# A change to a kernel

A Trainium2 kernel in raw Bass. Each change is traced through the code before it is run; then its result is given, and at the end why.

## The kernel

This version passes the check below. Parts that the changes do not touch are left out, as marked.

~~~python
from contextlib import ExitStack
import concourse.bass as bass
from concourse import mybir
ALU = mybir.AluOpType
ACT = mybir.ActivationFunctionType
F32 = mybir.dt.float32
BF16 = mybir.dt.bfloat16
I32 = mybir.dt.int32
AX_X = mybir.AxisListType.X
P = 128
SRC_BITS = 14
LO_BITS = 7
BIG = float(2.0 ** 100)
# ... lines 14 to 17 left out
def center(v, link, agg, bias, squares, col, blocks):
    _, _, width = agg.shape
    link(v.tensor_tensor(agg, agg, bias[:, :].unsqueeze(1).broadcast_to([P, blocks, width]), ALU.add))
# ... lines 21 to 45 left out
            link(v.tensor_tensor(cmpb[:, :, 0:j], sj.broadcast_to([P, blocks, j]), score[:, :, 0:j], ALU.is_gt))
            link(v.tensor_tensor(order[:, :, 0:j], order[:, :, 0:j], cmpb[:, :, 0:j], ALU.add))
    link(v.tensor_reduce(col[:, 0, :], score[:, :, :], AX_X, ALU.max))
    return v.tensor_tensor(cmpb[:, :, :], score[:, :, :],
                           col[:, 0, :].unsqueeze(2).broadcast_to([P, blocks, exp]), ALU.subtract)
def share_gates(v, link, order, gexp, col, gate, blocks):
    exp = order.shape[2]
    link(v.scalar_tensor_tensor(out=gexp[:, :, :], in0=order[:, :, :], scalar=1.5, in1=gexp[:, :, :],
                                op0=ALU.is_lt, op1=ALU.mult))
    link(v.tensor_reduce(col[:, 1, :], gexp[:, :, :], AX_X, ALU.add))
    link(v.reciprocal(col[:, 5, :], col[:, 1, :]))
    return v.tensor_tensor(gate, gexp[:, :, :], col[:, 5, :].unsqueeze(2).broadcast_to([P, blocks, exp]), ALU.mult)
def adj_ffn_kernel(nc, x, adj, item_feat, W_item, b_item, W_user, b_user, W_gat, att_src, att_dst, b_gat,
                   ln_gamma, ln_beta, W1, b1, W2, b2, edge_index, out):
    N, D = x.shape
    NI = item_feat.shape[0]
    E = edge_index.shape[1]
    HEADS, EXP = att_src.shape
    HE = HEADS * EXP
    FF = W1.shape[2]
    ROW = HE + 2 * HEADS
    BATCH = 512
    NB = -(-N // BATCH)
    GR = BATCH // 32
    LAST_ROWS = N - (NB - 1) * BATCH
    LAST_COLS = -(-LAST_ROWS // 32) * 32
# ... lines 72 to 78 stand in the diff
    LW = max(LOADS) * 32
    CHUNKS = LOADS
    assert sum(CHUNKS) == KT
    COFF = [sum(CHUNKS[:c]) for c in range(len(CHUNKS))]
    NCH = len(CHUNKS)
    PER = NCH // NLD
# ... lines 85 to 91 stand in the diff
    VC = 2 * VH
    UC = 480
    NBLK = NB * BATCH // P
    TPB = 6
    CAP = TPB * P
    HG = 8
    PARTS = 3
    TRI = 3
    NTRI = BATCH // P * TPB // TRI
    ROWS_AS = NTRI * PARTS * HEADS
    TINY = float(2.0 ** -126)
    OUT_OF_LIST = 131072
    EMPTY = 200 << SRC_BITS
    HIST_FROM = 11
    HIST_N = 22
    NSIDE = 3
    SIDE_LAG = 2
    HIST_LAST = VC // HG - (NB - 1 - HIST_FROM) * HIST_N
    BASE_AFTER = 6
    PAIRS = NBLK // 2
    SHARE = 4096
    MOST = 2000
    ROUND = float(3 * 2 ** 22)
    assert NBLK % 2 == 0 and MOST + UC < SHARE and MOST > CAP
    assert VC % (2 * HG) == 0 and HIST_N % 2 == 0 and HIST_LAST > 0
    lists = nc.dram_tensor("edge_lists", [NBLK * CAP, 1], I32).ap()
    lanes_dram = nc.dram_tensor("edge_lanes", [NBLK, CAP], BF16).ap()
    with ExitStack() as ctx:
# ... lines 120 to 126 left out
        iota_lane = sb("iota_lane", [P, P], BF16)
        lane_col = sb("lane_col", [P, 1])
        iota_blk = sb("iota_blk", [P, NBLK])
        part_sel = sb("part_sel", [ROWS_AS, NTRI, HEADS, P], BF16)
        onesb = sb("onesb", [PARTS, P], BF16)
        clamp_count = sb("clamp_count", [P, NBLK])
        left_count = sb("left_count", [P, 1], I32)
        source = sb("source", [P, NBLK * TPB], I32)
        pass_one = ctx.enter_context(ExitStack())
        def hsb(name, shape, dt=F32):
            return pass_one.enter_context(nc.sbuf_tensor(name, shape, dt))
        slot = hsb("slot", [P, UC], I32)
        pay = hsb("pay", [P, UC], I32)
        w_userT = hsb("w_userT", [P, P])
        w_rows = hsb("w_rows", [P, ROW])
        bias_user = hsb("bias_user", [P, 1])
        h_items = hsb("h_items", [P, KT, D])
        h_rest = hsb("h_rest", [RES, D])
        prep = ctx.enter_context(ExitStack())
        def psb(name, shape, dt=F32):
            return prep.enter_context(nc.sbuf_tensor(name, shape, dt))
        def psem(name):
            return prep.enter_context(nc.semaphore(name))
        edge_x = psb("edge_x", [P, HC], I32)
        edge_y = psb("edge_y", [P, HC], I32)
        bufA = psb("bufA", [P, HC], I32)
# ... lines 153 to 160 stand in the diff
        side_lane = psb("side_lane", [P, NSIDE, HG, P], BF16)
# ... lines 162 to 168 stand in the diff
        both = psb("both", [P, PAIRS])
        hist_ps = prep.enter_context(nc.psum_tensor("hist_ps", [NBLK, P], F32))
        base_ps = prep.enter_context(nc.psum_tensor("base_ps", [P, NBLK], F32))
        s_ld = psem("edges_loaded")
        s_free = psem("edge_buffers_free")
        s_ldy = psem("second_destinations_loaded")
        s_ldx = psem("second_sources_loaded")
        s_const = psem("constants_ready")
        s_prep = psem("prep_step")
        s_hot = psem("onehots_ready")
        s_side = psem("lane_sides_ready")
        s_cum = psem("running_counts_read")
        s_step = psem("counts_parted")
        s_clamp = psem("counts_turned")
        s_hist = psem("onehots_used")
        s_z = psem("histogram_cleared")
        s_tot = psem("totals_ready")
        s_base = psem("bases_ready")
        s_left = psem("leftover_ready")
        s_leftp = psem("leftover_summed")
        s_slot = psem("slots_ready")
        e_halves = edge_index.rearrange("a (p h c) -> a h p c", p=P, h=2)
        def prep_steps(dve, v):
            n = [0]
            def step(ins, width=0):
                n[0] += 1
                ins.then_inc(s_prep, 1)
                yield 0.1 + width / 960.0
                dve.wait_ge(s_prep, n[0])
            def compact(key, shift, length, spare, marks, kept):
                for bit in compact_stages(length):
                    nxt = 2 * bit
                    last = nxt >= length
                    m = min(length - bit, kept) if last else length - bit
                    yield from step(v.tensor_scalar(marks[:, bit:bit + m], shift[:, bit:bit + m], bit, None,
                                                    ALU.bitwise_and), m / 2)
                    if not last:
                        yield from step(v.scalar_tensor_tensor(out=spare[:, nxt:length], in0=marks[:, nxt:length],
                                                               scalar=0.0, in1=shift[:, nxt:length],
                                                               op0=ALU.is_equal, op1=ALU.mult), length - nxt)
                        if length - bit > nxt:
                            yield from step(v.copy_predicated(spare[:, nxt:length - bit], marks[:, nxt + bit:length],
                                                              shift[:, nxt + bit:length]), length - nxt - bit)
                    yield from step(v.copy_predicated(key[:, 0:m], marks[:, bit:bit + m], key[:, bit:bit + m]), m)
                    spare, shift = shift, spare
            invalid, holes = bufA[:, :].bitcast(F32), bufB[:, :].bitcast(F32)
            for h, (code, src) in enumerate(((edge_x, edge_y), (edge_y, edge_x))):
# ... lines 216 to 219 left out
                yield from step(v.tensor_scalar(invalid, code[:, :], float(N), None, ALU.is_ge), HC / 2)
                yield from step(v.tensor_tensor_scan(holes, invalid, invalid, 0.0, ALU.add, ALU.max), HC)
                yield from step(v.scalar_tensor_tensor(out=bufC[:, :], in0=invalid, scalar=0.0, in1=holes,
                                                       op0=ALU.is_equal, op1=ALU.mult), HC)
                yield from step(v.tensor_scalar(nval[:, h:h + 1], holes[:, HC - 1:HC], -1.0, float(HC),
                                                ALU.mult, ALU.add))
                yield from step(v.tensor_scalar(code[:, :], code[:, :], SRC_BITS, None, ALU.logical_shift_left), HC / 2)
                if h == 1:
                    dve.wait_ge(s_ldx, 16)
                yield from step(v.tensor_scalar(src[:, :], src[:, :], float(N - 1), None, ALU.min), HC / 2)
                yield from step(v.tensor_tensor(code[:, :], code[:, :], src[:, :], ALU.bitwise_or), HC)
                if h == 0:
                    v.nop().then_inc(s_free, 1)
                yield from compact(code[:, :], bufC[:, :], HC, bufB[:, :], bufA[:, :], VH)
                yield from step(v.tensor_copy(valid[:, h * VH:(h + 1) * VH], code[:, 0:VH]), VH / 2)
                if h == 0:
                    v.nop().then_inc(s_free, 1)
            dve.wait_ge(s_const, 1)
            dst_i, work, live_i, clamped_i, loose_i = (t[:, 0:VC] for t in (bufA, bufB, bufC, edge_x, edge_y))
            live, clamped, loose = live_i.bitcast(F32), clamped_i.bitcast(F32), loose_i.bitcast(F32)
            for h in range(2):
                yield from step(v.tensor_scalar(live[:, h * VH:(h + 1) * VH], iota_col[:, :], nval[:, h:h + 1], None,
                                                ALU.is_lt), VH / 2)
            yield from step(v.tensor_scalar(work, valid[:, :], (1 << SRC_BITS) - 1, None, ALU.bitwise_and), VC / 2)
            yield from step(v.scalar_tensor_tensor(out=clamped, in0=work, scalar=float(N - 1), in1=live,
                                                   op0=ALU.is_ge, op1=ALU.mult), VC)
            yield from step(v.scalar_tensor_tensor(out=loose, in0=work, scalar=float(N - 1), in1=live,
                                                   op0=ALU.is_lt, op1=ALU.mult), VC)
# ... lines 248 to 272 stand in the diff
            yield from step(v.tensor_scalar(c[6], c[6], float(NBLK - 1), None, ALU.min), UC / 2)
            yield from step(v.tensor_scalar(live2, iota_col[:, 0:UC], nval[:, 2:3], None, ALU.is_lt), UC / 2)
            yield from step(v.scalar_tensor_tensor(out=blk_of, in0=live2, scalar=float(P), in1=c[6],
                                                   op0=ALU.mult, op1=ALU.add), UC)
            yield from step(v.tensor_scalar(keep, blk_of, float(P + PAIRS), None, ALU.is_ge), UC / 2)
            yield from step(v.scalar_tensor_tensor(out=pair_of, in0=keep, scalar=float(-PAIRS), in1=blk_of,
                                                   op0=ALU.mult, op1=ALU.add), UC)
            yield from step(v.tensor_scalar(share, keep, 1.0 / SHARE - 1.0, 1.0, ALU.mult, ALU.add), UC / 2)
            yield from step(v.memset(rank, 0.0), UC / 2)
            first, second = tot[:, 0:PAIRS], tot[:, PAIRS:NBLK]
            for b in range(PAIRS):
                yield from step(v.scalar_tensor_tensor(out=same, in0=pair_of, scalar=iota_blk[:, b:b + 1], in1=share,
                                                       op0=ALU.is_equal, op1=ALU.mult,
                                                       accum_out=both[:, b:b + 1]), UC)
            yield from step(v.tensor_scalar(first, both[:, :], ROUND, None, ALU.add))
            yield from step(v.tensor_scalar(first, first, -ROUND, None, ALU.add))
            yield from step(v.tensor_tensor(second, both[:, :], first, ALU.subtract))
            yield from step(v.tensor_scalar(second, second, float(SHARE), None, ALU.mult))
            v.nop().then_inc(s_tot, 1)
            yield "bases"
            dve.wait_ge(s_base, 1)
            yield from step(v.tensor_scalar(base[:, :], base_ps[:, :], float(MOST), None, ALU.min))
            yield from step(v.scalar_tensor_tensor(out=both[:, :], in0=base[:, PAIRS:NBLK], scalar=1.0 / SHARE,
                                                   in1=base[:, 0:PAIRS], op0=ALU.mult, op1=ALU.add))
            for b in range(PAIRS):
                yield from step(v.scalar_tensor_tensor(out=same, in0=pair_of, scalar=iota_blk[:, b:b + 1], in1=share,
                                                       op0=ALU.is_equal, op1=ALU.mult), UC)
                yield from step(v.tensor_tensor_scan(count, same, same, both[:, b:b + 1], ALU.add, ALU.max), UC)
                yield from step(v.copy_predicated(rank, same.bitcast(I32), count), UC)
            yield from step(v.tensor_scalar(same, rank, -0.305, ROUND, ALU.add, ALU.add), UC / 2)
            yield from step(v.tensor_scalar(same, same, -ROUND, None, ALU.add), UC / 2)
            yield from step(v.tensor_tensor(rank, rank, same, ALU.subtract), UC)
            yield from step(v.scalar_tensor_tensor(out=rank, in0=rank, scalar=float(SHARE), in1=same,
                                                   op0=ALU.mult, op1=ALU.subtract), UC)
            yield from step(v.tensor_tensor(rank, rank, keep, ALU.mult), UC)
            yield from step(v.tensor_tensor(rank, rank, same, ALU.add), UC)
            yield from step(v.scalar_tensor_tensor(out=keep, in0=rank, scalar=float(CAP), in1=live2,
                                                   op0=ALU.is_le, op1=ALU.mult), UC)
            yield from step(v.tensor_tensor_scan(count, live2, keep, 0.0, ALU.add, ALU.subtract), UC)
            yield from step(v.scalar_tensor_tensor(out=same, in0=blk_of, scalar=float(CAP), in1=rank,
                                                   op0=ALU.mult, op1=ALU.add), UC)
            yield from step(v.tensor_scalar(same, same, float(-(P * CAP + 1 + OUT_OF_LIST)), None, ALU.add), UC / 2)
            yield from step(v.tensor_tensor(same, same, keep, ALU.mult), UC)
            yield from step(v.tensor_scalar(slot[:, :], same, float(OUT_OF_LIST), None, ALU.add), UC / 2)
            v.nop().then_inc(s_slot, 1)
            yield from step(v.tensor_scalar(nval[:, 0:2], nval[:, 0:2], float(-VH), 0.0, ALU.add, ALU.max))
            yield from step(v.tensor_scalar(nval[:, 2:3], nval[:, 2:3], float(-UC), 0.0, ALU.add, ALU.max))
            yield from step(v.tensor_reduce(nval[:, 3:4], nval[:, 0:3], AX_X, ALU.add))
            yield from step(v.tensor_tensor(nval[:, 4:5], nval[:, 3:4], count[:, UC - 1:UC], ALU.add))
# ... lines 322 to 332 left out
        with setup:
# ... lines 334 to 347 left out
            empties = ssb("empties", [P, NBLK * TPB], I32)
# ... lines 349 to 363 left out
            def _(sp):
                sp.dma_start(edge_x[:, :], e_halves[1, 0]).then_inc(s_ld, 16)
                sp.dma_start(edge_y[:, :], e_halves[0, 0]).then_inc(s_ld, 16)
# ... lines 367 to 382 left out
            def _(pool):
# ... lines 384 to 414 left out
                pool.dma_start(edge_y[:, :], e_halves[1, 1]).then_inc(s_ldy, 16)
# ... lines 416 to 495 left out
        table = nc.dram_tensor("node_table", [NB * BATCH, ROW], F32).ap()
        one = ExitStack()
        with one:
            def osb(name, shape, dt=F32):
                return one.enter_context(nc.sbuf_tensor(name, shape, dt))
            def sem(name):
                return one.enter_context(nc.semaphore(name))
            osb("raw_starts_here", [P, 24])
            raw = osb("raw", [P, NRAW, GR * LW])
            turned = osb("turned", [P, NT, GR * CW])
            raw_rest = osb("raw_rest", [32, GR, 32])
            turned_rest = osb("turned_rest", [32, GR, 32])
            list_rows = bufA[0:NBLK, 0:CAP]
            lane_rows = bufB[0:NBLK, 0:CAP // 2].bitcast(BF16)
            xt = osb("xt", [P, 2, 4, D])
            u = osb("u", [P, 4, D])
            uT = osb("uT", [P, BATCH])
            rT = osb("rT", [P, BATCH])
            x1 = osb("x1", [P, 2, 4, D])
            y = osb("y", [P, 4, D])
            yT = osb("yT", [P, BATCH])
            rows = osb("rows", [P, 2, 4, ROW])
            ignored = osb("ignored", [P, 2, 4, D], BF16)
            eps_col = osb("eps_col", [P, 1])
            total = osb("total", [P, 2, 4])
            minus = osb("minus", [P, 2, 4])
            spread = osb("spread", [P, 2, 4])
# ... lines 523 to 530 stand in the diff
            y_ps = one.enter_context(nc.psum_tensor("y_ps", [P, 4, P], F32))
            row_ps = one.enter_context(nc.psum_tensor("row_ps", [P, 4, ROW], F32))
            s_raw = [sem(f"adj_loaded{k}") for k in range(NRAW)]
            s_turn = sem("adj_turned")
            s_mm = sem("chunk_multiplied")
            s_rawr = sem("rest_loaded")
            s_turnr = sem("rest_turned")
            s_mmr = sem("rest_multiplied")
            s_x = [sem(f"x_loaded{k}") for k in range(2)]
            s_sum = sem("row_sums_ready")
            s_mean = sem("means_ready")
            s_sq = sem("square_sums_ready")
            s_dev = sem("deviations_ready")
            s_inv = sem("inverses_ready")
            s_u = sem("u_ready")
            s_ut = sem("u_turned")
            s_utc = sem("uT_copied")
            s_wu = sem("batch_multiplied")
            s_relu = sem("relu_done")
            s_rt = sem("r_turned")
            s_x1 = sem("x1_ready")
            s_y = sem("y_ready")
            s_yt = sem("y_turned")
            s_ytc = sem("yT_copied")
            s_row = sem("rows_projected")
            s_rowc = sem("rows_copied")
# ... lines 557 to 582 left out
            def half(i, par):
                return i // 2 if isinstance(i, int) else (i - par) // 2
            def turned_before(i, c):
                return i * NCH + (c - NRAW + 1) * PER
# ... lines 587 to 595 left out
            def load_span(eng, i, c, quads):
                nb = LOADS[c]
                wait_alone(eng, s_turn, turned_before(i, c))
                for q in quads:
                    c0 = QW * q + 32 * LOFF[c]
                    load_rows(eng, i, raw[32 * q:32 * q + 32, c % NRAW, 0:GR * 32 * nb].rearrange(
                        "p (g w) -> p g w", g=GR), slice(c0, c0 + 32 * nb), s_raw[c % NRAW])
            block = one.enter_context(nc.Block())
            @block.gpsimd
            def _(pool):
                pool.wait_ge(s_free, 2)
                pool.dma_start(edge_x[:, :], e_halves[0, 1]).then_inc(s_ldx, 16)
                pool.wait_ge(s_slot, 1)
                for j in range(UC):
# ... lines 610 to 612 left out
                pool.wait_ge(s_scat, 16 * UC)
# ... lines 614 to 620 left out
            def _(sp):
                def body(i, par):
# ... lines 623 to 625 left out
                    def rows_of(t, n, i):
                        at = i * BATCH
                        return t[at:at + n, :] if isinstance(at, int) else t[bass.ds(at, n), :]
# ... lines 629 to 632 left out
                    sp.dma_start(xt[:, par, 0:whole_x, :],
                                 rows_of(x, whole_x * P, i).rearrange("(t p) f -> p t f", p=P)).then_inc(s_x[par], 16)
                    if over_x:
                        sp.dma_start(xt[0:over_x, par, whole_x, :], x[u0 + whole_x * P:u0 + n_rows, :]
                                     ).then_inc(s_x[par], 16)
                    wait_alone(sp, s_turnr, i)
                    load_rows(sp, i, raw_rest[:, :, 0:RES], slice(KT * P, NI), s_rawr)
                    for c in range(NLD):
# ... lines 641 to 643 left out
            def _(pe):
                def histogram(g0, n, c):
                    for idx in range(c * n // NCH, (c + 1) * n // NCH):
                        pe.wait_ge(s_hot, g0 + idx + 1)
                        pe.wait_ge(s_side, g0 + idx + 1)
                        for j in range(HG):
# ... lines 650 to 652 left out
                        mm.then_inc(s_hist, 1)
                def turn_r(i):
                    pe.wait_ge(s_relu, i)
                    wait(pe, s_x1, i - 1)
                    for k in range(4):
                        mm = nc.tensor.transpose(r_ps[:, k, :], rT[:, k * P:(k + 1) * P], ident[:, :])
                    mm.then_inc(s_rt, 1)
                def turn_y(i):
                    pe.wait_ge(s_y, i)
                    wait(pe, s_ytc, i - 1)
                    for k in range(4):
                        mm = nc.tensor.transpose(y_ps[:, k, :], y[:, k, :], ident[:, :])
                    mm.then_inc(s_yt, 1)
                def project(i):
                    pe.wait_ge(s_ytc, i)
                    wait(pe, s_rowc, i - 1)
                    for k in range(4):
                        mm = nc.tensor.matmul(row_ps[:, k, :], yT[:, k * P:(k + 1) * P], w_rows[:, :],
                                              start=(k == 0), stop=True, skip_group_check=True)
                    mm.then_inc(s_row, 1)
                def body(i, par, hist=None):
                    first = isinstance(i, int) and i == 0
                    cols = LAST_COLS if isinstance(i, int) and i == NB - 1 else BATCH
                    wait(pe, s_relu, i - 1)
                    pe.wait_ge(s_turnr, i + 1)
                    nc.tensor.matmul(acc[par][:, 0:cols], h_rest[:, :], turned_rest[0:RES, 0:cols // 32, :], start=True, stop=False,
# ... lines 679 to 685 stand in the diff
                        mm.then_inc(s_mm, 1)
                        if hist is not None:
                            histogram(*hist, c)
                        if c == 2 and not first:
                            turn_r(i)
                        if c == 5:
                            pe.wait_ge(s_u, i + 1)
                            wait(pe, s_utc, i)
# ... lines 694 to 702 stand in the diff
                                     skip_group_check=True).then_inc(s_wu, 1)
                def tail(i, par):
                    turn_r(i)
                    turn_y(i)
                    project(i)
                for i in range(3):
                    body(i, i % 2)
                with pe.Fori(0, (BASE_AFTER - 2) // 2) as k:
                    body(k * 2 + 3, 1)
                    body(k * 2 + 4, 0)
                pe.wait_ge(s_tot, 1)
                nc.tensor.matmul(base_ps[:, :], tri[:, :], tot[:, :], start=True, stop=True).then_inc(s_base, 1)
                with pe.Fori(0, (HIST_FROM - 1 - BASE_AFTER) // 2) as k:
                    body(k * 2 + BASE_AFTER + 1, 1)
                    body(k * 2 + BASE_AFTER + 2, 0)
                pe.wait_ge(s_z, 1)
                nc.tensor.matmul(hist_ps[:, :], hot_blk[:, 0, 0, :], side_lane[:, 0, 0, :], start=True, stop=False,
                                 skip_group_check=True).then_inc(s_hist, 2)
                for i in range(HIST_FROM, NB):
                    body(i, i % 2, ((i - HIST_FROM) * HIST_N, HIST_N if i < NB - 1 else HIST_LAST))
                pe.wait_ge(s_left, 1)
                nc.tensor.matmul(base_ps[:, 0:1], ones[:, :], nval[:, 4:5], start=True, stop=True).then_inc(s_leftp, 1)
                tail(NB, 0)
                pe.wait_ge(s_step, 2)
                nc.tensor.transpose(base_ps[:, :], stepped[:, :], ident[0:NBLK, 0:NBLK]).then_inc(s_clamp, 1)
            @block.scalar
            def _(act):
                def relu(i, par):
                    act.wait_ge(s_wu, i)
                    wait(act, s_rt, i - 1)
                    nc.scalar.activation(rT[:, :], acc[par][:, :], ACT.Relu, bias=bias_user[:, 0:1]).then_inc(s_relu, 1)
                def deviate(src, which, value):
# ... lines 735 to 742 left out
                    for k in range(4):
                        ins = nc.scalar.activation(ignored[:, 1, k, :], src[:, k, :], ACT.Square,
                                                   bias=minus[:, which, k:k + 1],
# ... lines 746 to 748 left out
                    nc.scalar.activation(dev[:, which, :], spread[:, which, :], ACT.Sqrt, bias=eps_col[:, :],
                                         scale=1.0 / D).then_inc(s_dev, 1)
                def normalize(dst, src, which, value):
                    act.wait_ge(s_inv, value)
                    for k in range(4):
                        ins = nc.scalar.activation(dst[:, k, :], src[:, k, :], ACT.Identity,
                                                   bias=shift[:, which, k:k + 1], scale=rdev[:, which, k:k + 1])
                    return ins
                def turn_out(i):
                    act.wait_ge(s_yt, i)
                    wait(act, s_row, i - 1)
                    wait(act, s_ytst, (i - 1) * 16)
                    nc.scalar.activation(yT[:, :], y_ps[:, :, :], ACT.Copy).then_inc(s_ytc, 1)
                    act.wait_ge(s_ytc, i)
                    act.dma_start(yT_dram[i - 1] if isinstance(i, int) else
                                  yT_dram[bass.ds(i - 1, 1)].rearrange("a p c -> p (a c)"), yT[:, :]).then_inc(s_ytst, 16)
                def rows_out(i, par):
                    act.wait_ge(s_row, i)
                    wait(act, s_rowst[par], half(i - 1, par) * 16)
                    nc.scalar.activation(rows[:, par, :, :], row_ps[:, :, :], ACT.Copy).then_inc(s_rowc, 1)
                    act.wait_ge(s_rowc, i)
                    act.dma_start(dram_rows(table, i), rows[:, par, :, :]).then_inc(s_rowst[par], 16)
                def dram_rows(t, i):
                    at = (i - 1) * BATCH
                    r = t[at:at + BATCH, :] if isinstance(at, int) else t[bass.ds(at, BATCH), :]
                    return r.rearrange("(t p) f -> p t f", p=P)
                def sides(i, c):
                    if c < 0:
                        i, c = i - 1, c + NCH
                    if not isinstance(i, int) or i < HIST_FROM:
                        return
                    g0, n = (i - HIST_FROM) * HIST_N, HIST_N if i < NB - 1 else HIST_LAST
                    for g in range(g0 + c * n // NCH, g0 + (c + 1) * n // NCH):
# ... lines 782 to 788 stand in the diff
                    sides(i, c - SIDE_LAG)
                def body(i, par):
                    first = isinstance(i, int) and i == 0
                    if first:
                        act.wait_ge(s_zero, 1)
                    for c in range(0, 3):
                        load(i, c)
                    act.wait_ge(s_x[par], half(i, par) * 16 + 16 + (16 if isinstance(i, int) and i == NB - 1 else 0))
                    deviate(xt[:, par, :, :], 0, 1 if first else i * 2)
                    for c in range(3, 5):
                        load(i, c)
                    if not first:
                        relu(i, 1 - par)
                    load(i, 5)
                    normalize(u, xt[:, par, :, :], 0, 1 if first else i * 2).then_inc(s_u, 1)
                    for c in range(6, 9):
                        load(i, c)
                    act.wait_ge(s_ut, i + 1)
                    wait(act, s_wu, i)
                    nc.scalar.activation(uT[:, :], u_ps[:, :, :], ACT.Copy).then_inc(s_utc, 1)
                    load(i, 9)
# ... lines 810 to 825 stand in the diff
                def tail(i, par):
                    for c in range(SIDE_LAG):
                        sides(i, c - SIDE_LAG)
                    relu(i, 1)
                    act.wait_ge(s_x1, i)
                    deviate(x1[:, 1, :, :], 1, i * 2)
                    normalize(y, x1[:, 1, :, :], 1, i * 2).then_inc(s_y, 1)
                    act.dma_start(dram_rows(x1_dram, i), x1[:, 1, :, :]).then_inc(s_x1st[1], 16)
                    turn_out(i)
                    rows_out(i, 1)
                    for k in range(2):
                        act.wait_ge(s_x1st[k], NB // 2 * 16)
                        act.wait_ge(s_rowst[k], NB // 2 * 16)
                    act.wait_ge(s_ytst, NB * 16)
                for i in range(3):
                    body(i, i % 2)
                with act.Fori(0, (HIST_FROM - 3) // 2) as k:
                    body(k * 2 + 3, 1)
                    body(k * 2 + 4, 0)
                act.wait_ge(s_z, 1)
                for i in range(HIST_FROM, NB):
                    body(i, i % 2)
                tail(NB, 0)
            @block.vector
            def _(dve):
                v = nc.vector
                at = [0, 0]
                def link(ins):
                    at[1] += 1
                    ins.then_inc(s_dve, 1)
                    dve.wait_ge(s_dve, at[0] + at[1])
# ... lines 857 to 861 left out
                def add_x(i, par):
                    dve.wait_ge(s_rt, i)
                    wait(dve, s_x1st[par], half(i - 1, par) * 16)
                    dve.wait_ge(s_x[par], half(i - 1, par) * 16 + 16 + (16 if isinstance(i, int) and i == NB else 0))
                    v.tensor_tensor(x1[:, par, :, :], r_ps[:, :, :], xt[:, par, :, :], ALU.add).then_inc(s_x1, 1)
                def onehots(g0, n, c):
                    for idx in range(c * n // NCH, (c + 1) * n // NCH):
                        dve.wait_ge(s_hist, g0 + idx + 1 if not isinstance(g0 + idx, int) or g0 + idx else 2)
                        for j in range(HG):
                            at_e = (g0 + idx) * HG + j
                            edge = blk_edge[:, at_e:at_e + 1] if isinstance(at_e, int) else blk_edge[:, bass.ds(at_e, 1)]
                            ins = v.tensor_scalar(hot_blk[:, idx % 2, j, :], iota_tail[:, :], edge, None, ALU.is_equal)
                        ins.then_inc(s_hot, 1)
                going = [True]
                def prepare(i):
                    if going[0] or i > BASE_AFTER:
                        going[0] = run_prep(prep_chain, RANK_US if i > BASE_AFTER else PREP_US)
                def body(i, par, hist=None):
                    first = isinstance(i, int) and i == 0
                    at[0], at[1] = (0, 0) if first else ((i - 1) * 2 + 1, 0)
                    last = isinstance(i, int) and i == NB - 1
                    if first:
                        v.memset(xt[:, :, :, :], 0.0)
                        v.memset(eps_col[:, :], LN_EPS)
                        v.memset(raw_rest[:, :, :], 0.0).then_inc(s_zero, 1)
                    wait(dve, s_mmr, i)
                    dve.wait_ge(s_rawr, (i + 1) * 16 + (16 if last else 0))
                    v.transpose(turned_rest[:, :, :].rearrange("p g r -> p (g r)"),
                                raw_rest[:, :, :].rearrange("p g r -> p (g r)")).then_inc(s_turnr, 1)
                    for c, nb in enumerate(CHUNKS):
                        n = (LAST_COLS if last else BATCH) * nb
                        wait(dve, s_mm, i * NCH + c - NT + 1)
                        ld, piece = divmod(c, PER)
                        if piece == 0:
                            extra = 64 * (ld // NRAW + 1) if last else 0
# ... lines 897 to 903 stand in the diff
                        else:
                            prepare(i)
                        if c == 3:
# ... lines 907 to 913 stand in the diff
                    add_x(i, 1)
                    invert(1, i * 2)
                    dve.wait_ge(s_lists, 32)
                    v.tensor_scalar(source[:, :], source[:, :], (1 << SRC_BITS) - 1, None, ALU.bitwise_and)
                    link(v.tensor_scalar(list_rows, list_rows, SRC_BITS, None, ALU.logical_shift_right))
                    v.tensor_copy(lane_rows.rearrange("b (t p) -> b t p", p=P),
                                  list_rows.rearrange("b (p t) -> b t p", p=P)).then_inc(s_rows2, 1)
                    dve.wait_ge(s_hist, 2 + VC // HG)
                    v.tensor_copy(sided[:, :], hist_ps[:, :]).then_inc(s_cum, 1)
                    dve.wait_ge(s_leftp, 1)
                    v.tensor_copy(left_count[:, :], base_ps[:, 0:1])
                    dve.wait_ge(s_cum, 1)
                    v.tensor_tensor(stepped[:, 1:P], sided[:, 1:P], sided[:, 0:P - 1], ALU.subtract
                                    ).then_inc(s_step, 1)
                    v.tensor_tensor(stepped[:, 0:1], sided[:, 0:1], sided[:, P - 1:P], ALU.add).then_inc(s_step, 1)
                    dve.wait_ge(s_clamp, 1)
                    v.tensor_scalar(clamp_count[:, :], base_ps[:, :], 0.5, None, ALU.mult)
                for i in range(HIST_FROM):
                    body(i, i % 2)
                    if i == BASE_AFTER and going[0]:
                        going[0] = run_prep(prep_chain, 1e9)
                run_prep(prep_chain, 1e9)
                with dve.Fori(0, (NB - 1 - HIST_FROM) // 2) as k:
                    body(k * 2 + HIST_FROM, 1, (k * (2 * HIST_N), HIST_N))
                    body(k * 2 + HIST_FROM + 1, 0, (k * (2 * HIST_N) + HIST_N, HIST_N))
                body(NB - 1, 1, ((NB - 1 - HIST_FROM) * HIST_N, HIST_LAST))
# ... lines 940 to 959 left out
        assert NB % PAIR == 0
        two = ExitStack()
        with two:
# ... lines 963 to 1080 left out
            def _(sp):
# ... lines 1082 to 1096 left out
                def store(i):
                    sp.wait_ge(s_comb, i * UB + blocks_of(i))
                    at, n = i * BATCH, LAST_ROWS if i == NB - 1 else BATCH
                    whole, over = divmod(n, P)
                    sp.dma_start(out[at:at + whole * P, :].rearrange("(t p) f -> p t f", p=P),
                                 x1u[:, i % NX, 0:whole, :]).then_inc(s_outst[i % NX], 16)
                    if over:
                        sp.dma_start(out[at + whole * P:at + n, :], x1u[0:over, i % NX, whole, :]
# ... lines 1105 to 1136 left out
            def _(pe):
# ... lines 1138 to 1207 left out
                def body(i):
# ... lines 1209 to 1215 left out
                    def first(f):
# ... lines 1217 to 1227 left out
                    first(0)
# ... lines 1229 to 1231 left out
                    first(1)
# ... lines 1233 to 1236 left out
                    first(2)
# ... lines 1238 to 1241 left out
                    first(3)
# ... lines 1243 to 1247 left out
                    first(4)
# ... lines 1249 to 1254 left out
                    first(5)
# ... lines 1256 to 1263 left out
                    first(6)
# ... lines 1265 to 1267 left out
                    first(7)
# ... lines 1269 to 1278 left out
            def _(act):
# ... lines 1280 to 1308 left out
                def mask(i, k):
# ... lines 1310 to 1313 left out
                    nc.scalar.activation(maskT[:, i % 2, k * TP8:(k + 1) * TP8, :], hotT[:, i % 2, k * TP8:(k + 1) * TP8, :],
                                         ACT.Copy, bias=-BIG, scale=BIG).then_inc(s_mask, 1)
                def gelu(i, f):
# ... lines 1317 to 1320 left out
                    nc.scalar.activation(hidden[:, i % NHB, f, 0:cols_of(i)], hid_ps[:, 0:cols_of(i)], ACT.Gelu,
                                         bias=b1_sb[:, e, k:k + 1]).then_inc(s_gelu, 1)
# ... lines 1323 to 1589 left out
        with every:
# ... lines 1591 to 1596 left out
            all_src = gsb("all_src", [P, EC], I32)
            all_dst = gsb("all_dst", [P, EC], I32)
            col_src = gsb("col_src", [P, 1], I32)
# ... lines 1600 to 1669 left out
            def _(sp):
                left = sp.value_load(left_count[0:1, 0:1], min_val=0, max_val=E)
                with sp.If(left > 0):
# ... lines 1673 to 1683 left out
                    def body(b, n):
# ... lines 1685 to 1687 left out
                        at = (b % 4) * P
                        yb = yb[:, at:at + P] if isinstance(b, int) else yb[:, bass.ds(at, P)]
# ... lines 1690 to 1742 left out
            def _(act):
                left = act.value_load(left_count[0:1, 0:1], min_val=0, max_val=E)
                with act.If(left > 0):
# ... lines 1746 to 1753 left out
                    def body(b, n):
                        act.wait_ge(s_ghm, b + 1)
                        for f in range(EXP * HALF_FF):
                            e, k = divmod(f, HALF_FF)
                            ins = nc.scalar.activation(ghid[:, f, :], ghid_ps[f // 4][:, f % 4, :], ACT.Gelu,
                                                       bias=gb1[:, e, k:k + 1])
# ... lines 1760 to 1769 left out
            def _(dve):
                v = nc.vector
                at = [0, 0]
                def link(ins):
                    at[1] += 1
                    ins.then_inc(s_dve, 1)
                    dve.wait_ge(s_dve, at[0] + at[1])
                left = dve.value_load(left_count[0:1, 0:1], min_val=0, max_val=E)
                with dve.If(left > 0):
                    dve.wait_ge(s_gin, 16 * G_LOADS)
                    dve.wait_ge(s_gid, 1)
                    link(v.tensor_scalar(all_src[:, :], all_src[:, :], float(N - 1), None, ALU.min))
# ... lines 1782 to 1787 left out
                    SETUP = at[1]
                    COL_LINKS, BLK_LINKS = 4, 11
                    with dve.Fori(0, ALL_COLS) as k:
                        at[0], at[1] = k * (COL_LINKS + NBLK * BLK_LINKS) + SETUP, 0
# ... lines 1792 to 1802 left out
                        assert at[1] == COL_LINKS
                        with dve.Fori(0, NBLK) as b:
                            at[0], at[1] = k * (COL_LINKS + NBLK * BLK_LINKS) + b * BLK_LINKS + (SETUP + COL_LINKS), 0
# ... lines 1806 to 1831 left out
                            GOT = at[1]
                    assert GOT == BLK_LINKS, GOT
                    AFTER = ALL_COLS * (COL_LINKS + NBLK * BLK_LINKS) + SETUP
                    v.memset(gx1[:, :], 0.0).then_inc(s_gfree, 1)
                    def body(b, n):
                        at[0], at[1] = b * G_TAIL_LINKS + AFTER, 0
# ... lines 1838 to 1861 left out
                    assert at[1] == G_TAIL_LINKS, at[1]
# ... lines 1863 to 1880 left out
~~~

## The check

Each version is built for the chip and then run in the instruction-level simulator with its race detector on. The run must end, and the outputs must be finite and agree with the reference within bounds. A version can fail by a data race, a semaphore race, a deadlock, NaN or inf, wrong values, a read of memory that it has not written, or a refusal by the build. The simulator fills memory that was never written with NaN and refuses most reads of bytes that still belong to an earlier tile.

## Change 1, to the kernel above

~~~diff
--- before.py
+++ after.py
@@ -72,7 +72,7 @@
     KT = NI // P
     QW = KT * 32
     RES = NI - KT * P
-    LOADS = [5] * 6 + [4] * 12
+    LOADS = [6] * 3 + [5] * 12
     assert sum(LOADS) == KT
     LOFF = [sum(LOADS[:c]) for c in range(len(LOADS))]
     NLD = len(LOADS)
@@ -85,7 +85,7 @@
     CW = max(CHUNKS) * 32
     NRAW = 3
     NT = 2
-    assert NLD % NRAW == 0 and NCH % NT == 0
+    assert NLD % NRAW == 0 and NT == 2
     EC = E // P
     HC = EC // 2
     VH = 736
@@ -153,8 +153,12 @@
         bufB = psb("bufB", [P, HC], I32)
         bufC = psb("bufC", [P, HC], I32)
         valid = psb("valid", [P, VC], I32)
-        codeB = psb("codeB", [P, VC], I32)
-        blk_edge = valid[:, :].bitcast(F32)
+        blk_edge = edge_x[:, 0:VC].bitcast(F32)
+        TAIL = HC - VC
+        def lane_edges(e0, e1):
+            k, at = e0 // TAIL, VC + e0 % TAIL
+            assert (e1 - 1) // TAIL == k
+            return (bufC, edge_x, edge_y)[k][:, at:at + e1 - e0].bitcast(F32)
         iota_col = psb("iota_col", [P, VH])
         iota_tail = psb("iota_tail", [P, NBLK], BF16)
         tri = psb("tri", [P, P])
@@ -162,7 +166,6 @@
         sided = psb("sided", [NBLK, P])
         stepped = psb("stepped", [NBLK, P])
         hot_blk = psb("hot_blk", [P, 2, HG, NBLK], BF16)
-        lane_edge = psb("lane_edge", [P, VC])
         nval = psb("nval", [P, 5])
         tot = psb("tot", [P, NBLK])
         base = psb("base", [P, NBLK])
@@ -248,25 +251,27 @@
             yield from step(v.tensor_scalar(dst_i, valid[:, :], SRC_BITS, None, ALU.logical_shift_right), VC / 2)
             yield from step(v.tensor_scalar(dst_i, dst_i, float(N), None, ALU.min), VC / 2)
             yield from step(v.tensor_scalar(work, dst_i, P - 1, None, ALU.bitwise_and), VC / 2)
-            yield from step(v.tensor_scalar(lane_edge[:, :], work, -1.0, 0.5, ALU.mult, ALU.add), VC / 2)
-            yield from step(v.tensor_copy(codeB[:, :], valid[:, :]), VC / 2)
+            for e0 in range(0, VC, TAIL):
+                e1 = min(e0 + TAIL, VC)
+                yield from step(v.tensor_scalar(lane_edges(e0, e1), work[:, e0:e1], -1.0, 0.5, ALU.mult, ALU.add),
+                                (e1 - e0) / 2)
             yield from step(v.tensor_scalar(work, dst_i, LO_BITS, None, ALU.logical_shift_right), VC / 2)
-            yield from step(v.scalar_tensor_tensor(out=blk_edge[:, :], in0=clamped, scalar=float(P), in1=work,
+            yield from step(v.scalar_tensor_tensor(out=blk_edge, in0=clamped, scalar=float(P), in1=work,
                                                    op0=ALU.mult, op1=ALU.add), VC)
             yield from step(v.memset(side_lane[:, 0, 0, :], 0.0))
             yield from step(v.memset(hot_blk[:, 0, 0, :], 0.0))
             v.nop().then_inc(s_z, 1)
-            fixed, holes2, shift2, marks2 = dst_i.bitcast(F32), work.bitcast(F32), live_i, clamped_i
+            fixed, holes2, shift2, marks2 = dst_i.bitcast(F32), work.bitcast(F32), live_i, work
             yield from step(v.tensor_scalar(fixed, loose, 0.0, None, ALU.is_equal), VC / 2)
             yield from step(v.tensor_tensor_scan(holes2, fixed, fixed, 0.0, ALU.add, ALU.max), VC)
             yield from step(v.tensor_tensor(shift2, loose, holes2, ALU.mult), VC)
             yield from step(v.tensor_scalar(nval[:, 2:3], holes2[:, VC - 1:VC], -1.0, float(VC), ALU.mult, ALU.add))
-            yield from compact(codeB[:, :], shift2, VC, dst_i, marks2, UC)
+            yield from compact(valid[:, :], shift2, VC, dst_i, marks2, UC)
             c = [b[:, k * UC:(k + 1) * UC] for b in (bufA, bufB) for k in range(HC // UC)]
             blk_of, live2, same, count = (c[k].bitcast(F32) for k in range(4))
             rank, keep = c[4].bitcast(F32), c[5].bitcast(F32)
             pair_of, share = c[6].bitcast(F32), c[7].bitcast(F32)
-            short = codeB[:, 0:UC]
+            short = valid[:, 0:UC]
             yield from step(v.tensor_scalar(pay[:, :], short, (1 << (SRC_BITS + LO_BITS)) - 1, None,
                                             ALU.bitwise_and), UC / 2)
             yield from step(v.tensor_scalar(c[6], short, SRC_BITS + LO_BITS, None, ALU.logical_shift_right), UC / 2)
@@ -523,8 +528,8 @@
             dev = osb("dev", [P, 2, 4])
             rdev = osb("rdev", [P, 2, 4])
             shift = osb("shift", [P, 2, 4])
-            PREP_US = 1.1
-            RANK_US = 0.9
+            PREP_US = 1.32
+            RANK_US = 1.08
             acc = [one.enter_context(nc.psum_tensor(f"acc{k}", [P, BATCH], F32)) for k in range(2)]
             u_ps = one.enter_context(nc.psum_tensor("u_ps", [P, 4, P], F32))
             r_ps = one.enter_context(nc.psum_tensor("r_ps", [P, 4, P], F32))
@@ -679,7 +684,7 @@
                                      skip_group_check=True).then_inc(s_mmr, 1)
                     for c, nb in enumerate(CHUNKS):
                         pe.wait_ge(s_turn, i * NCH + c + 1)
-                        t = turned[:, c % NT, 0:GR * 32 * nb].rearrange("p (g b r) -> p g b r", g=GR, b=nb)
+                        t = turned[:, (par * NCH + c) % NT, 0:GR * 32 * nb].rearrange("p (g b r) -> p g b r", g=GR, b=nb)
                         for b in range(nb):
                             mm = nc.tensor.matmul(acc[par][:, 0:cols], h_items[:, COFF[c] + b, :], t[:, 0:cols // 32, b, :],
                                                   start=False, stop=False, skip_group_check=True)
@@ -694,9 +699,9 @@
                             for k in range(4):
                                 mm = nc.tensor.transpose(u_ps[:, k, :], u[:, k, :], ident[:, :])
                             mm.then_inc(s_ut, 1)
+                        if c == 11 and not first:
+                            turn_y(i)
                         if c == 12 and not first:
-                            turn_y(i)
-                        if c == 14 and not first:
                             project(i)
                     pe.wait_ge(s_utc, i + 1)
                     nc.tensor.matmul(acc[par][:, 0:cols], w_userT[:, :], uT[:, 0:cols], start=False, stop=True,
@@ -782,7 +787,7 @@
                         act.wait_ge(s_hist, max(g - NSIDE, -1) + 3)
                         for j in range(HG):
                             ins = nc.scalar.activation(side_lane[:, g % NSIDE, j, :], iota_lane[:, :], ACT.Sign,
-                                                       bias=lane_edge[:, g * HG + j:g * HG + j + 1])
+                                                       bias=lane_edges(g * HG + j, g * HG + j + 1))
                         ins.then_inc(s_side, 1)
                 def load(i, c):
                     load_span(act, i, c, (2, 3))
@@ -810,16 +815,16 @@
                     if not first:
                         act.wait_ge(s_x1, i)
                         deviate(x1[:, 1 - par, :, :], 1, i * 2 + 1)
-                    for c in range(10, 13):
+                    for c in range(10, 12):
                         load(i, c)
                     if not first:
                         normalize(y, x1[:, 1 - par, :, :], 1, i * 2 + 1).then_inc(s_y, 1)
                         act.dma_start(dram_rows(x1_dram, i), x1[:, 1 - par, :, :]).then_inc(s_x1st[1 - par], 16)
-                    for c in range(13, 16):
+                    for c in range(12, 14):
                         load(i, c)
                     if not first:
                         turn_out(i)
-                    for c in range(16, 18):
+                    for c in range(14, NLD):
                         load(i, c)
                     if not first:
                         rows_out(i, 1 - par)
@@ -897,7 +902,7 @@
                             dve.wait_ge(s_raw[ld % NRAW], (i * (NLD // NRAW) + ld // NRAW + 1) * 64 + extra)
                         groups = n // (32 * nb)
                         span = raw[:, ld % NRAW, 0:GR * 32 * LOADS[ld]].rearrange("p (g w) -> p g w", g=GR)
-                        v.transpose(turned[:, c % NT, 0:n].rearrange("p (g w) -> p g w", g=groups),
+                        v.transpose(turned[:, (par * NCH + c) % NT, 0:n].rearrange("p (g w) -> p g w", g=groups),
                                     span[:, 0:groups, piece * nb * 32:(piece + 1) * nb * 32]).then_inc(s_turn, 1)
                         if hist is not None:
                             onehots(*hist, c)
@@ -907,7 +912,7 @@
                             invert(0, 1 if first else i * 2)
                         if c == 6 and not first:
                             add_x(i, 1 - par)
-                        if c == 10 and not first:
+                        if c == 9 and not first:
                             invert(1, i * 2 + 1)
                 def tail(i, par):
                     at[0], at[1] = (NB - 1) * 2 + 1, 0
~~~

### Trace

1. Hunks in order.
- LOADS becomes [6]*3+[5]*12. This moves NLD, NCH, LOFF, COFF, LW, CW, and so `raw` and `turned`.
- The NT assert is relaxed.
- `codeB` and `lane_edge` go. `blk_edge` becomes edge_x[0:VC], and `lane_edges` uses the tails of bufC, edge_x and edge_y.
- Prep: the lane values go to the tails, marks2 becomes `work`, and compaction runs on `valid`.
- PREP_US and RANK_US are scaled up.
- The `turned` slot becomes (par*NCH+c)%NT on PE and DVE.
- PE: turn_y at c=11, project at c=12.
- ACT: bias from `lane_edges`; loads regrouped as 10..11, 12..13, 14.
- DVE: invert(1) at c=9.

2. Constants. The sum 18+60=78 equals the old 30+48, so `sum(LOADS) == KT` holds. NLD=NCH=15, PER=1, and 15%3=0. VC=1472. The eight slices c[0..7] need HC//UC=4, so HC is 1920..2399. HIST_LAST=184-(NB-12)*22>0 with even NB allows NB=20 (HIST_LAST 8, NBLK 80). The input sizes are not printed. HC=2000 fits the thirds implied by VH=736 and gives TAIL=528.

3. Does `lane_edges` cover 1472 columns? Ranges 0..528, 528..1056 and 1056..1472 map to bufC, edge_x and edge_y, columns from 1472, ending at 2000, 2000 and 1888. The assert (e1-1)//TAIL==k holds: 527//528=0, 1055//528=1, 1471//528=2. ACT asks for one column at a time, so it never crosses. Only HC below 1963 would need a fourth buffer. That is a small residual risk, since E is not shown.

4. Space per partition. `raw` is 3*16*192*4=36864 against 30720. `turned` is 2*16*192*4=24576 against 20480. Growth is 10240 B, and the removed pair frees 2*5888=11776 B. The net is 1536 B less, and the base shift of 11776 is a multiple of 512.

5. Is anything live in the tails when they are written? bufC, edge_x and edge_y were used at full HC only in the h loop, which ended with the copy to `valid`. The edge_x DMA was waited by `dve.wait_ge(s_ldx, 16)`; the s_ldy wait is left out, though edge_y was read as code for h=1. Later prep writes bufC[0:VC] through live_i, bufA and bufB through c[k], and list_rows and lane_rows in bufA and bufB. None reaches a tail of the three buffers.

6. Is `blk_edge` over `clamped` safe? The instruction reads clamped and writes the same columns with the same AP and element size; in1 is work in bufB. Later writers of `clamped`'s columns: the old marks2 was one, and it is now `work`. No printed line writes edge_x[0:VC] afterwards, since the pool DMA into edge_x precedes s_ldx.

7. marks2 and holes2 now share bufB. Order: holes2 is scanned, shift2=loose*holes2 goes to bufC, nval[:,2:3] reads holes2's last column, then `compact` writes marks. holes2 is dead by then. Spare is bufA (`fixed`, dead) and shift is bufC; they swap without touching bufB. Each step is followed by a wait on s_prep, which the Trainium skill requires for a same-engine read-after-write on VectorE.

8. `valid` compacted in place: work, dst_i and blk_edge have already consumed it. `short` reads valid[:,0:UC] before c[6] is written in bufB, and no slice touches valid. The removed codeB copy has no other reader.

9. Does ACT read lane values only after they are written? `v.nop().then_inc(s_z, 1)` comes after the s_prep waits that cover the lane writes, and ACT has `act.wait_ge(s_z, 1)` before i=11. sides(11,-2) becomes i=10 and returns. DVE reads blk_edge after its own s_prep waits.

10. `turned` slots. The global chunk is g=15i+c and its parity is that of i+c, which is (par*15+c)%2 when par=i%2. Callers: Fori bodies 3/4, 7/8 and 11/12 pass 1/0, and body(NB-1,1) has i=19. DVE waits s_mm>=g-1, so chunk g-2 is multiplied. At i=1,c=0: g=15, slot 1, wait 14, covering chunk 13 (slot 1). Middle i=7,c=4: g=109, slot 1, wait 108, covering chunk 107. Last i=19,c=14: g=299, slot 1, wait 298, covering 297. The slots agree on both engines.

11. `raw` slots. A load waits turned i*15+c-2, covering c-3. For i=1,c=0 that is 13, so chunk 12, slot 0, is free. The DVE wait is (i*5+ld//3+1)*64: five loads per slot per batch, four quads each. The last batch adds 64 per load for the split rows. Widths: nb=6 gives 16*192=3072 columns, and last groups=288*6/192=9.

12. Deadlock between ACT and PE without histograms. ACT issues loads 10 and 11, then waits s_inv for y. DVE reaches c=9 with load 9 in and s_dev given before load 10. PE at c=11 needs load 11, issued before normalize y, then s_y. ACT loads 12 and 13 wait turned +10 and +11, then turn_out waits s_yt. PE at c=12 needs load 12 and s_ytc. ACT load 14 waits turned +12, and DVE chunk 11 needs mm +10, which is available. rows_out follows project. No cycle.

13. With histograms, does PE at c=11 wait for a side not yet issued? histogram(11) precedes turn_y and needs the side of chunk 11. That is issued by sides(i,13-2) inside load 13, just before turn_out. histogram(12) needs the side from load 14, which comes after turn_out; turn_out needs only turn_y, from c=11. Both close, without spare distance.

14. Side reuse. With n=22 the chunk bounds are 0,1,2,4,5,7,8,10,11,13,14,16,17,19,20,22. The load 12 side, chunk 10, groups 14 and 15, waits for group 12, chunk 8. Load 14, group 18, waits for 15, chunk 10. Load 4, group 3, waits for 0. Next batch's load 1, group 21, waits for 18, chunk 12, before project's wait. PE reaches each of these without a later ACT action.

15. DVE onehots(9), group 13, waits for group 11 used (chunk 8), whose side comes from load 10, before normalize y. Then invert(1) runs, so s_inv is met. onehots(6) before add_x waits for group 7, side from load 7, while ACT waits s_x1 only after load 9. For i=19, eight groups end at chunks 13 and 14, and tail's two sides calls supply those.

16. Prep budget. 15 calls at 1.32 equal 18 at 1.1. Bodies 6 and 10 force the rest, so s_tot and s_slot still arrive. PE issues the base matmul before body 7, so DVE's s_base wait in body 7 closes. invert still gives two links per body.

17. Left out: lines 641-643, 322-332 and the SP loop details. Nothing printed depends on 18 chunks. `raw_starts_here` keeps its relative offset.

18. Weighing. No fault was found. The riskiest new access is ACT's bias read from the tails, closed by s_z after the s_prep waits. Next is the c=11 turn_y against the load 13 side, closed by the order of load 13 before turn_out. What remains is E's size and unseen lines. The forecast is a pass.

Verdict before the run: it passes the check (chance of passing: 88 in 100).

### Result

The version passed the check. It also gave the right result on a Trainium2 chip.

## Why change 1 passed

A near version deadlocked:

~~~text
DeadlockException: Deadlock detected!
simulate(): machine quiescent with 21 timeline(s) still parked — deadlock:
  Core 0: PE waits for ACT, ACT waits for PE.
  The program has branches, so an instruction said to be still to come may never run.
  Core 0: PE is stuck at I-3998 (Matmult, kernel.py:655): lane_sides_ready (Sem107) is 19 and must be >= 20. ACT I-7824 (Activation, kernel.py:789) would add 1, but comes 12 instructions after I-7809, where ACT is stuck; 164 more instructions would add to it.
  Core 0: ACT is stuck at I-7809 
~~~

From that version to this one:

~~~diff
--- before.py
+++ after.py
@@ -702,5 +702,5 @@
                         if c == 11 and not first:
                             turn_y(i)
-                        if c == 13 and not first:
+                        if c == 12 and not first:
                             project(i)
                     pe.wait_ge(s_utc, i + 1)
~~~

The tight place is where PE calls `project(i)` against ACT's lane sides. ACT's `load(i, c)` ends in `sides(i, c - SIDE_LAG)`, so load 14, the last before `rows_out`, supplies the sides of chunk 12. The sides of chunk 13 come only from load 0 of the next body (in the last batch, from `tail`), through `i, c = i - 1, c + NCH`.

`rows_out` begins with `act.wait_ge(s_row, i)`, and `project` increments `s_row`. In batch 11, with `HIST_N = 22` and 15 chunks, chunk 12 holds groups 17 and 18 and chunk 13 holds group 19. With `if c == 12`, `histogram` needs at most `s_side` 19, which load 14 has supplied before `rows_out`.

In the near version `project` sits behind `histogram` of chunk 13. That needs `s_side >= 20`, whose side ACT issues only after `rows_out`. The message shows this: `lane_sides_ready` is 19 and must be 20, and I-7824 comes 12 instructions after the stuck I-7809. The message is cut before naming I-7809's semaphore; likely it is the wait on `s_row`. The rule comes from the code: the work PE does before `project` may use only sides that ACT issues before `rows_out`.

The trace in hindsight. The forecast was right. Steps 12 to 14 decided it. Step 13 places chunk 12's side at load 14 and finds no spare distance, but relates it only to `turn_out`. The condition that the near version breaks, that PE needs no side later than load 14's before `project`, is touched by "rows_out follows project" in step 12, which leaves the sides out, and step 18 ranks the bias reads and `turn_y` higher.

One deduction is too strong: the slices `c[0]` to `c[7]` in step 2 need `HC//UC` to be at least 4, so they give HC no upper bound of 2399; the verdict does not rest on that bound. Steps 2 and 3 rest on guessed sizes (HC 2000, NB 20), and step 16 on the unseen `run_prep` and `invert`. The pass settles that this size builds and that the tails hold the lane values; the chip run gave the right result too.

To carry over. When a chunk count or the place of a cross-engine step changes in a loop with lagged production, list which chunk's data the producer has issued before each of its own waits, and check that the consumer's step answering that wait needs no later chunk.
